# Per-element selected linear layer, residual feed-forward base and routed LoRA experts

A Trainium2 kernel in raw Bass, and a series of changes to it. Each change is traced through the code, then its result is given.

For each batch element the kernel multiplies the input by a weight chosen through `ids`, then applies a base matrix, bias, residual and a routed LoRA product. Operands are split into high and low float32r parts by the scalar and vector queues, and the tensor queue accumulates the high-high, high-low and low-high products in PSUM. The base product is built from column blocks and block sums (`B00` to `T3`) in `x_ps`, `z_ps`, `w_ps` and `v_ps`, with a plain middle strip in `pl_ps`, and the vector queue adds the results into `res` or subtracts them from it. Element 0 has its own path, the following elements run through `element(b)`, partly in `Fori` loops, and the last is written out separately. Counting semaphores such as `x_ps_done`, `x_added` and `stored` order the five queues and the transfers.

## The inputs

The reference program's inputs, by name, type and shape:

~~~text
x: float32 [8, 256, 1024]
itok_B_3_7: int32 [8]
L0_cond_weight: float32 [8, 1024, 1024]
L0_ffn_base_W: float32 [1024, 1024]
L0_ffn_base_b: float32 [1024]
L0_ffn_router_W: float32 [15, 1024]
L0_ffn_router_b: float32 [15]
L0_ffn_A: float32 [8, 16, 1024]
L0_ffn_B: float32 [8, 1024, 16]
L0_ffn_expert_map: int32 [15]
~~~

## The kernel

This version passes the check below. Parts that the changes do not touch are left out, as marked.

~~~python
from contextlib import ExitStack
import concourse.bass as bass
from concourse import mybir
F32 = mybir.dt.float32
F32R = mybir.dt.float32r
I32 = mybir.dt.int32
ALU = mybir.AluOpType
ACT = mybir.ActivationFunctionType
AX = mybir.AxisListType
P = 128
W_SLOTS = 4
F32_CHUNKS = 1
LORA_SCALE = 32.0 / 16.0
WARM_UP = 13
MARK = 3.0e38
SBUF_FROM, SBUF_TO = 16512, 229344
B00, B10, B11, T1, T2, T4, T3 = range(7)
S1, S2, S3 = range(3)
def adaln_ffn_kernel(nc, xT, x, ids, wT, a_t, base_t, b_t, router_t, base_b, router_b, expert_map, out):
    NB, _, KC, T = xT.shape
    OC = wT.shape[1]
    D = KC * P
    NT = T // P
    ER = b_t.shape[0]
    NR = expert_map.shape[0]
    E = (NR + 1) // 2
    R = ER // E
    AR = ER + NR + 1
    KH = KC // 2
    NP = 96
    NH = (D - NP) // 2
    PL = AR + NP
    DH = D // 2
    HALF = NP // 2
    N1, PLAIN, N2 = slice(0, NH), slice(NH, NH + NP), slice(NH + NP, D)
    H1, H2 = slice(0, DH), slice(DH, D)
    AT1, AT2 = slice(0, NH), slice(HALF, DH)
    assert 2 * PL <= 512 and DH <= 512 and OC == 2 * KH and NT == 2 and NB >= 4
    ORDER = [o for j in range(KH) for o in (j, j + KH)]
    PLAIN_ORDER = [*range(KH - 1), *range(KH, KC - 1), KH - 1, KC - 1]
    PIECES = 2
    KP = KC // PIECES
    with ExitStack() as ctx:
        def sem(name):
            return ctx.enter_context(nc.semaphore(name))
        spot = [SBUF_FROM]
        def sb(name, shape, dt=F32, over=None):
            size = 4
            for n in shape[1:]:
                size *= n
            offset = spot[0] if over is None else over
            if over is None:
                spot[0] += (size + 31) // 32 * 32
                assert spot[0] <= SBUF_TO, (name, spot[0])
            return nc.alloc_sbuf_tensor_at(name, shape, dt, offset=offset)
        def split_pair(name, shape):
            hi = sb(name + "_hi", shape, F32R)
            at = spot[0]
            lo = sb(name + "_lo", shape, F32R)
            return sb(name + "_raw", shape, F32, over=at), hi, lo
# ... lines 61 to 115 left out
        def bank(name, shape):
            return ctx.enter_context(nc.psum_tensor(name, shape, F32))
# ... lines 118 to 127 left out
        early_in = [sem(f"early_in{i}") for i in range(OC - W_SLOTS)]
        ar_in = sem("ar_in")
        pl_in = [sem(f"pl_in{h}") for h in range(2)]
        r00_in = sem("r00_in")
        r01_in = sem("r01_in")
        r10_in = sem("r10_in")
        r11_in = sem("r11_in")
        b_in = sem("b_in")
        small_in = sem("small_in")
        bias_in = sem("bias_in")
        res_in = [sem(f"res_in{t}") for t in range(NT)]
        stored = [sem(f"stored{t}") for t in range(NT)]
        stored_first = [sem(f"stored_first{t}") for t in range(NT)]
        x0_hi_done = sem("x0_hi_done")
        x0_lo_done = sem("x0_lo_done")
        x_hi_done = sem("x_hi_done")
        x_lo_done = sem("x_lo_done")
        w_hi_done = sem("w_hi_done")
        w_lo_done = sem("w_lo_done")
        ar_hi_done = sem("ar_hi_done")
        ar_lo_done = sem("ar_lo_done")
        pl_hi_done = sem("pl_hi_done")
        pl_lo_done = sem("pl_lo_done")
        blocks_hi_done = sem("blocks_hi_done")
        blocks_lo_done = sem("blocks_lo_done")
# ... lines 153 to 204 left out
        def w_uses(b, c):
            if isinstance(b, int) and b == 0:
                return 1
            return (OC // W_SLOTS) * b + c // W_SLOTS - (1 if c % W_SLOTS == 0 else 0)
        def split(b, c):
            return OC * b + c - F32_CHUNKS + 1
        def pair(j):
            return slice(j, j + KH + 1, KH)
        def x_adds(b, i):
            return 4 * b + i - 3
        def z_adds(b, i):
            return 2 * b + i - 1
        @block.sync
        def _(sp):
            sp.dma_start(ids_sb[:, :], ids).then_inc(ids_in, 16)
            def adapter(b):
                return sp.value_load(ids_sb[0:1, bass.ds(b, 1)], min_val=0, max_val=wT.shape[0] - 1)
            def load_w(a, c):
                sp.dma_start(w_raw[:, c % W_SLOTS, :, :],
                             wT[bass.ds(a, 1), ORDER[c]].rearrange("a p k o -> (a p) k o")).then_inc(w_in[c % W_SLOTS], 16)
            def load_x(b, first=False):
                for h in range(2):
                    k = slice(h * KH, (h + 1) * KH)
                    src = xT[b, :, k, :] if first else xT[bass.ds(b, 1), :, k, :].rearrange("b p k t -> (b p) k t")
                    sp.dma_start(x_raw[:, k, 1, :], src).then_inc(x_in[h], 16)
            def load_plain(h):
                k = slice(h * KH, (h + 1) * KH)
                sp.dma_start(pl_raw[:, k, AR:PL], base_t[:, k, PLAIN]).then_inc(pl_in[h], 16)
            def load_block(dst, half, cols, landed):
                sp.dma_start(dst, base_t[:, half * KH:(half + 1) * KH, cols]).then_inc(landed, 16)
            def load_res(b, t, first=False):
                if not first:
                    if isinstance(b, int) and b == 1:
                        sp.wait_ge(stored_first[t], 16)
                    else:
                        sp.wait_ge(stored[t], 16 * (b - 1))
                sp.dma_start(res[:, t, :], x[b, t * P:(t + 1) * P, :] if first else
                             x[bass.ds(b, 1), t * P:(t + 1) * P, :].rearrange("b p d -> (b p) d")).then_inc(res_in[t], 16)
            def store(b, t, cols):
                dst = out[b, t * P:(t + 1) * P, cols] if isinstance(b, int) else \
                    out[bass.ds(b, 1), t * P:(t + 1) * P, cols].rearrange("b p d -> (b p) d")
                sp.dma_start(dst, res[:, t, cols]).then_inc(stored[t], 16)
            def store_element(b, last=False):
                sp.wait_ge(z_added, z_adds(b, 2))
                store(b, 0, slice(0, D))
                if last:
                    sp.wait_ge(v_added, b + 1)
                    store(b, 1, H2)
                sp.wait_ge(x_added, x_adds(b, 4))
                store(b, 1, H1 if last else slice(0, D))
            def stage1_loads(b, this, nxt, last=False):
                for c in range(OC):
                    if c + W_SLOTS < OC or (not last and c < W_SLOTS + 2):
                        sp.wait_ge(y_ps_done, OC * b + c + 1)
                        load_w(this if c + W_SLOTS < OC else nxt, (c + W_SLOTS) % OC)
                    if c in (3, 4):
                        load_res(b, c - 3)
            def stage2_moves(b, nxt):
                sp.wait_ge(y_ps_done, OC * b + OC)
                load_x(b + 1)
                sp.wait_ge(w_ps_done, b + 1)
                for c in (2, 3):
                    load_w(nxt, c)
                store_element(b)
            sp.wait_ge(ids_in, 16)
            id0 = adapter(0)
            sp.dma_start(w_raw[:, 0, :, :], wT[bass.ds(id0, 1), 0].rearrange("a p k o -> (a p) k o")).then_inc(w0_in, 16)
            for c in range(1, W_SLOTS):
                load_w(id0, c)
            for i in range(OC - W_SLOTS):
                sp.dma_start(early_raw[i][:, :, :], wT[bass.ds(id0, 1), ORDER[W_SLOTS + i]].rearrange("a p k o -> (a p) k o")).then_inc(early_in[i], 16)
            sp.dma_start(a_raw[:, :, :], a_t).then_inc(ar_in, 16)
            sp.dma_start(router_raw[:, :, :], router_t).then_inc(ar_in, 16)
            for h in range(2):
                load_plain(h)
            load_block(hi_raw[:, :, T4, :], 0, N1, r00_in)
# ... lines 281 to 283 left out
            for src, dst in ((expert_map, map_i), (router_b, router_bias)):
                sp.dma_start(dst[:, :], src.rearrange("(a n) -> a n", a=1).to_broadcast([P, src.shape[0]])).then_inc(small_in, 16)
            sp.dma_start(b_raw[:, :], b_t).then_inc(b_in, 16)
            sp.dma_start(bias[:, :], base_b.rearrange("(a n) -> a n", a=1).to_broadcast([P, D])).then_inc(bias_in, 16)
            sp.wait_ge(y_ps_done, F32_CHUNKS)
            sp.wait_ge(x0_lo_done, PIECES)
            for t in range(NT):
                load_res(0, t, first=True)
            id1 = adapter(1)
            for c in range(W_SLOTS):
                sp.wait_ge(y_ps_done, W_SLOTS + c + 1)
                load_w(id1, c)
            load_x(1, first=True)
            id2 = adapter(2)
            stage1_loads(1, id1, id2)
            with sp.Fori(1, NB - 2) as b:
                nxt, after = adapter(b + 1), adapter(b + 2)
                stage2_moves(b, nxt)
                stage1_loads(b + 1, nxt, after)
            final = adapter(NB - 1)
            stage2_moves(NB - 2, final)
            stage1_loads(NB - 1, final, None, last=True)
            store_element(NB - 1, last=True)
            sp.wait_ge(stored[0], 16 * (NB - 1))
            sp.wait_ge(stored[1], 16 * NB)
        @block.scalar
        def _(act):
            def evacuate(b, c):
                act.wait_ge(y_ps_done, OC * b + c + 1)
                nc.scalar.copy(y_sum[:, ORDER[c], :], y_ps[:, c % 2, T:2 * T]).then_inc(y_part_done, 1)
            def make_y_hi(b, j):
                act.wait_ge(y_sum_done, OC * b + 2 * j + 2)
                nc.scalar.copy(y_hi[:, pair(j), :], y_sum[:, pair(j), :]).then_inc(y_hi_done, 1)
            def adapter_hi(b, c):
                act.wait_ge(w_in[c % W_SLOTS], 16 * w_uses(b, c))
                nc.scalar.copy(w_hi[:, c % W_SLOTS, :, :], w_raw[:, c % W_SLOTS, :, :]).then_inc(w_hi_done, 1)
            def early_hi(c):
                act.wait_ge(early_in[c - W_SLOTS], 16)
                if c - W_SLOTS >= F32_CHUNKS:
                    act.wait_ge(y_ps_done, c - W_SLOTS + 1)
                nc.scalar.copy(w_hi[:, c % W_SLOTS, :, :], early_raw[c - W_SLOTS][:, :, :]).then_inc(w_hi_done, 1)
            def sums_hi(b):
                act.wait_ge(s_done, KH * b)
                nc.scalar.copy(s_hi[:, :, :, :], s_ps[:, :, :].rearrange("p s (j t) -> p s j t", t=P)).then_inc(s_hi_done, 1)
            def ar_part(b):
                act.wait_ge(ar_done, 2 * b + 2)
                nc.scalar.copy(ar_sum[:, :, :], pl_ps[:, :, PL:PL + AR]).then_inc(ar_part_done, 1)
            def make_x_hi(b):
                for h in range(2):
                    k = slice(h * KH, (h + 1) * KH)
                    act.wait_ge(x_in[h], 16 * b)
                    nc.scalar.copy(x_split[:, k, 0, :], x_raw[:, k, 1, :]).then_inc(x_hi_done, 1)
            def fourth_hi(b):
                act.wait_ge(s4_done, b)
                nc.scalar.copy(y_hi[:, 0:KH, P:T], y_sum[:, 0:KH, P:T]).then_inc(s4_hi_done, 1)
            def exponential(b):
                act.wait_ge(shifted, b + 1)
                nc.scalar.activation(prob[:, :, :], shift[:, :, :], ACT.Exp).then_inc(exp_done, 1)
            def make_hwt_hi(b):
                act.wait_ge(hwt_done, b + 1)
                nc.scalar.copy(hwt_hi[:, :, :], v_ps[:, 0:T].rearrange("p (t n) -> p t n", n=P)).then_inc(hwt_hi_done, 1)
            def ar_hi():
                act.wait_ge(ar_in, 32)
                nc.scalar.copy(pl_hi[:, :, 0:ER], a_raw[:, :, :]).then_inc(ar_hi_done, 1)
                nc.scalar.copy(pl_hi[:, :, ER:ER + NR], router_raw[:, :, :]).then_inc(ar_hi_done, 1)
            def plain_hi(h):
                k = slice(h * KH, (h + 1) * KH)
                act.wait_ge(pl_in[h], 16)
                nc.scalar.copy(pl_hi[:, k, AR:PL], pl_raw[:, k, AR:PL]).then_inc(pl_hi_done, 1)
            def block_hi(block_of, src):
                nc.scalar.copy(st_hi[:, :, block_of, :], src).then_inc(blocks_hi_done, 1)
            def element(b, last=False):
                for c in range(OC):
                    if not last or c + 2 < OC:
                        adapter_hi(b, c + 2)
                    evacuate(b, c)
                    if c % 2:
                        make_y_hi(b, c // 2)
                    if isinstance(b, int) and b == 1 and c == 6:
                        act.wait_ge(t4_in, 16)
                        nc.scalar.copy(st_hi[:, :, T4, :], st_raw[:, :, T4, :]).then_inc(t4_hi_done, 1)
                sums_hi(b)
                if isinstance(b, int) and b == 1:
                    act.wait_ge(t3_in, 16)
                    nc.scalar.copy(st_hi[:, :, T3, :], st_raw[:, :, T3, :]).then_inc(t3_hi_done, 1)
                ar_part(b)
                exponential(b)
                if not last:
                    make_x_hi(b + 1)
                make_hwt_hi(b)
                fourth_hi(b)
            act.dma_start(x0_raw[:, :, :], xT[0]).then_inc(x0_in, 16)
            for j in range(PIECES):
                k = slice(j * KP, (j + 1) * KP)
                act.wait_ge(x0_in, 16)
                nc.scalar.copy(x_split[:, k, 0, :], x0_raw[:, k, :]).then_inc(x0_hi_done, 1)
            for c in range(F32_CHUNKS, W_SLOTS):
# ... lines 381 to 383 left out
            for c in range(OC):
# ... lines 385 to 394 left out
                if c == 6:
                    act.wait_ge(r00_in, 16)
                    act.wait_ge(w_lo_done, split(0, OC - 1))
                    block_hi(B00, hi_raw[:, :, T4, :])
            act.wait_ge(r10_in, 16)
            block_hi(B10, st_raw[:, :, T4, :])
            ar_part(0)
            act.wait_ge(t1_done, 1)
            nc.scalar.copy(st_hi[:, :, T1, :], st_raw[:, :, T2, :]).then_inc(t1_hi_done, 1)
            act.wait_ge(r11_in, 16)
            block_hi(B11, st_raw[:, :, T3, :])
            exponential(0)
            act.wait_ge(b_in, 16)
            act.wait_ge(ar_lo_done, 2)
            nc.scalar.copy(b_hi[:, :], b_raw[:, :]).then_inc(b_hi_done, 1)
            make_x_hi(1)
            make_hwt_hi(0)
            for c in (OC, OC + 1):
                adapter_hi(0, c)
            act.wait_ge(t2_in, 16)
            nc.scalar.copy(st_hi[:, :, T2, :], st_raw[:, :, T2, :]).then_inc(t2_hi_done, 1)
            element(1)
            with act.Fori(2, NB - 1) as b:
                element(b)
            element(NB - 1, last=True)
        @block.vector
        def _(dve):
            def adapter_lo(b, c):
                s = c % W_SLOTS
                dve.wait_ge(w_hi_done, split(b, c))
                nc.vector.tensor_tensor(w_lo[:, s, :, :], w_raw[:, s, :, :], w_hi[:, s, :, :], ALU.subtract).then_inc(w_lo_done, 1)
            def early_lo(c):
                dve.wait_ge(w_hi_done, split(0, c))
                dve.wait_ge(y_ps_done, c - W_SLOTS + 1)
                nc.vector.tensor_tensor(w_lo[:, c % W_SLOTS, :, :], early_raw[c - W_SLOTS][:, :, :], w_hi[:, c % W_SLOTS, :, :],
                                        ALU.subtract).then_inc(w_lo_done, 1)
            def make_x_lo(b):
                for h in range(2):
                    k = slice(h * KH, (h + 1) * KH)
                    dve.wait_ge(x_hi_done, 2 * (b - 1) + h + 1)
                    nc.vector.tensor_tensor(x_split[:, k, 1, :], x_raw[:, k, 1, :], x_split[:, k, 0, :],
                                            ALU.subtract).then_inc(x_lo_done, 1)
            def make_y_sum(b, c):
                dve.wait_ge(y_part_done, split(b, c))
                o = ORDER[c]
                nc.vector.tensor_tensor(y_sum[:, o, :], y_ps[:, c % 2, 0:T], y_sum[:, o, :], ALU.add).then_inc(y_sum_done, 1)
            def make_y_lo(b, j):
                dve.wait_ge(y_hi_done, KH * b + j + 1)
                nc.vector.tensor_tensor(y_lo[:, pair(j), :], y_sum[:, pair(j), :], y_hi[:, pair(j), :],
                                        ALU.subtract).then_inc(y_lo_done, 1)
            def sums(b, j):
                y00, y10, y11 = y_sum[:, j, 0:P], y_sum[:, j, P:T], y_sum[:, j + KH, P:T]
                s1, s2, s3 = (s_ps[:, i, j * P:(j + 1) * P] for i in (S1, S2, S3))
                dve.wait_ge(y_sum_done, OC * b + 2 * j + 2)
                nc.vector.tensor_tensor(s1, y10, y11, ALU.subtract).then_inc(s1_done, 1)
                nc.vector.tensor_tensor(s3, y00, y10, ALU.subtract)
                dve.wait_ge(s1_done, KH * (b - 1) + j + 1)
                nc.vector.tensor_tensor(s2, s1, y00, ALU.subtract).then_inc(s_done, 1)
            def sums_lo(b):
                dve.wait_ge(s_hi_done, b)
                nc.vector.tensor_tensor(s_lo[:, :, :, :], s_ps[:, :, :].rearrange("p s (j t) -> p s j t", t=P), s_hi[:, :, :, :],
                                        ALU.subtract).then_inc(s_lo_done, 1)
            def fourth(b):
                dve.wait_ge(ar_done, 2 * b + 1)
                dve.wait_ge(s_lo_done, b)
                nc.vector.tensor_tensor(y_sum[:, 0:KH, P:T], y_hi[:, KH:KC, 0:P], s_hi[:, S2, :, :], ALU.add).then_inc(s4_part_done, 1)
                nc.vector.tensor_tensor(s4_tmp[:, 0:KH, P:T], y_lo[:, KH:KC, 0:P], s_lo[:, S2, :, :], ALU.add).then_inc(s4_part_done, 1)
                dve.wait_ge(s4_part_done, 2 * b)
                nc.vector.tensor_tensor(y_sum[:, 0:KH, P:T], y_sum[:, 0:KH, P:T], s4_tmp[:, 0:KH, P:T], ALU.add).then_inc(s4_done, 1)
            def fourth_lo(b):
                dve.wait_ge(s4_hi_done, b)
                nc.vector.tensor_tensor(y_lo[:, 0:KH, P:T], y_sum[:, 0:KH, P:T], y_hi[:, 0:KH, P:T], ALU.subtract).then_inc(s4_lo_done, 1)
            def per_tile(ap, n):
                return ap.rearrange("p (t n) -> p t n", t=1).to_broadcast([P, NT, n])
# ... lines 469 to 488 left out
            def routing_gates(b):
# ... lines 490 to 501 left out
                nc.vector.reciprocal(inv_sum[:, :], row_sum[:, :]).then_inc(chain_done, 1)
                dve.wait_ge(chain_done, at + 10)
                nc.vector.tensor_reduce(gate[:, :, :], by_expert[:, :, :, :], AX.X, ALU.add).then_inc(gate_done, 1)
                dve.wait_ge(gate_done, 2 * b + 1)
                dve.wait_ge(chain_done, at + 11)
                nc.vector.scalar_tensor_tensor(out=gate_n[:, :, :], in0=gate[:, :, :], scalar=LORA_SCALE,
                                               in1=inv_sum[:, :].rearrange("p (t n) -> p t n", n=1).to_broadcast([P, NT, E]),
# ... lines 509 to 514 left out
            def make_hwt_lo(b):
                dve.wait_ge(hwt_hi_done, b + 1)
                nc.vector.tensor_tensor(hwt_lo[:, :, :], v_ps[:, 0:T].rearrange("p (t n) -> p t n", n=P), hwt_hi[:, :, :],
                                        ALU.subtract).then_inc(hwt_lo_done, 1)
            def add_bias(b, t):
                dve.wait_ge(res_in[t], 16 * (b + 1))
                nc.vector.tensor_tensor(res[:, t, :], res[:, t, :], bias[:, :], ALU.add).then_inc(res_biased, 1)
            def add(t, cols, ps):
                return nc.vector.tensor_tensor(res[:, t, cols], ps, res[:, t, cols], ALU.add)
            def take(t, cols, ps):
                return nc.vector.tensor_tensor(res[:, t, cols], res[:, t, cols], ps, ALU.subtract)
            def add_plain(b):
                dve.wait_ge(ar_done, 2 * b + 2)
                nc.vector.tensor_tensor(res[:, :, PLAIN], pl_ps[:, :, AR:PL], res[:, :, PLAIN], ALU.add).then_inc(pl_part_added, 1)
                dve.wait_ge(pl_part_added, b + 1)
                nc.vector.tensor_tensor(res[:, :, PLAIN], pl_ps[:, :, PL + AR:2 * PL], res[:, :, PLAIN], ALU.add).then_inc(pl_added, 1)
            def stage2(b, last):
                second = isinstance(b, int) and b == 1
                dve.wait_ge(res_biased, 2 * b + 2)
                dve.wait_ge(x_ps_done, x_adds(b, 1))
                add(0, N1, x_ps[:, AT1]).then_inc(x_added, 1)
                routing_gates(b)
                dve.wait_ge(z_ps_done, z_adds(b, 1))
                add(1, N2, z_ps[:, AT2]).then_inc(z_added, 1)
                if second:
                    t3_lo()
                else:
                    fourth(b)
                dve.wait_ge(x_ps_done, x_adds(b, 2))
                take(0, N2, x_ps[:, AT1]).then_inc(x_added, 1)
                make_hwt_lo(b)
                if second:
                    fourth(b)
                fourth_lo(b)
                if not last and not second:
                    make_x_lo(b + 1)
                dve.wait_ge(x_ps_done, x_adds(b, 3))
                dve.wait_ge(z_added, z_adds(b, 1))
                take(1, N2, x_ps[:, AT1]).then_inc(x_added, 1)
                if second:
                    t4_lo()
                    make_x_lo(b + 1)
                add_plain(b)
                dve.wait_ge(pl_added, b + 1)
                dve.wait_ge(w_ps_done, b + 1)
                dve.wait_ge(x_added, x_adds(b, 1))
                add(0, H1, w_ps[:, 0:DH]).then_inc(w_added, 1)
                dve.wait_ge(z_ps_done, z_adds(b, 2))
                dve.wait_ge(x_added, x_adds(b, 2))
                add(0, H2, z_ps[:, 0:DH]).then_inc(z_added, 1)
                dve.wait_ge(v_ps_done, b + 1)
                dve.wait_ge(x_added, x_adds(b, 3))
                add(1, H2, v_ps[:, 0:DH]).then_inc(v_added, 1)
                dve.wait_ge(x_ps_done, x_adds(b, 4))
                add(1, H1, x_ps[:, 0:DH]).then_inc(x_added, 1)
            def ar_lo():
                dve.wait_ge(ar_hi_done, 2)
                nc.vector.tensor_tensor(pl_lo[:, :, 0:ER], a_raw[:, :, :], pl_hi[:, :, 0:ER], ALU.subtract).then_inc(ar_lo_done, 1)
                nc.vector.tensor_tensor(pl_lo[:, :, ER:ER + NR], router_raw[:, :, :], pl_hi[:, :, ER:ER + NR],
                                        ALU.subtract).then_inc(ar_lo_done, 1)
            def plain_lo(h):
                k = slice(h * KH, (h + 1) * KH)
                dve.wait_ge(pl_hi_done, h + 1)
                nc.vector.tensor_tensor(pl_lo[:, k, AR:PL], pl_raw[:, k, AR:PL], pl_hi[:, k, AR:PL], ALU.subtract).then_inc(pl_lo_done, 1)
            def block_lo(n, block_of, src):
                dve.wait_ge(blocks_hi_done, n)
                nc.vector.tensor_tensor(st_lo[:, :, block_of, :], src, st_hi[:, :, block_of, :], ALU.subtract).then_inc(blocks_lo_done, 1)
            r00, r01 = hi_raw[:, :, T4, :], hi_raw[:, :, T3, :]
            r10, r11 = st_raw[:, :, T4, :], st_raw[:, :, T3, :]
            r_t1 = st_raw[:, :, T2, :]
            def block_sum_1():
                dve.wait_ge(r00_in, 16)
                dve.wait_ge(r01_in, 16)
                nc.vector.tensor_tensor(r_t1, r01, r00, ALU.add).then_inc(t1_done, 1)
            def t1_lo():
                dve.wait_ge(t1_hi_done, 1)
                nc.vector.tensor_tensor(st_lo[:, :, T1, :], r_t1, st_hi[:, :, T1, :], ALU.subtract).then_inc(t_lo_done, 1)
            def t2_lo():
                dve.wait_ge(t2_hi_done, 1)
                dve.wait_ge(t4_in, 16)
                nc.vector.tensor_tensor(st_lo[:, :, T2, :], st_raw[:, :, T2, :], st_hi[:, :, T2, :], ALU.subtract).then_inc(t_lo_done, 1)
            def t3_lo():
                dve.wait_ge(t3_hi_done, 1)
                nc.vector.tensor_tensor(st_lo[:, :, T3, :], st_raw[:, :, T3, :], st_hi[:, :, T3, :], ALU.subtract).then_inc(t_lo_done, 1)
            def t4_lo():
                dve.wait_ge(t4_hi_done, 1)
                nc.vector.tensor_tensor(st_lo[:, :, T4, :], st_raw[:, :, T4, :], st_hi[:, :, T4, :], ALU.subtract).then_inc(t_lo_done, 1)
            def element(b, last=False):
                second = isinstance(b, int) and b == 1
                dve.wait_ge(z_added, z_adds(b, 0))
                dve.wait_ge(w_added, b)
                dve.wait_ge(v_added, b)
                for c in range(OC):
                    if not last or c + 2 < OC:
                        adapter_lo(b, c + 2)
                    make_y_sum(b, c)
                    if c % 2:
                        sums(b, c // 2)
                        dve.wait_ge(s_done, KH * (b - 1) + c // 2 + 1)
                        make_y_lo(b, c // 2)
                    if second and c == 0:
                        t2_lo()
                    if c == 6:
                        add_bias(b, 0)
                add_bias(b, 1)
                sums_lo(b)
                routing_logits(b)
                stage2(b, last)
# ... lines 623 to 681 left out
        def _(pe):
            def stage1_chunk(b, c):
                s = c % W_SLOTS
                pe.wait_ge(w_lo_done, split(b, c))
                pe.wait_ge(y_sum_done, OC * b + c - 1)
                for k in range(KC):
                    nc.tensor.matmul(y_ps[:, c % 2, :], w_hi[:, s, k, :], x_split[:, k, :, :].rearrange("p s t -> p (s t)"),
                                     start=(k == 0), stop=False)
                    mm = nc.tensor.matmul(y_ps[:, c % 2, 0:T], w_lo[:, s, k, :], x_split[:, k, 0, :], start=False, stop=(k == KC - 1))
                mm.then_inc(y_ps_done, 1)
            def stage1_float32(c):
                if c > 0:
                    pe.wait_ge(w_in[c], 16)
                for k in range(KC):
                    if c == 0 and k == 0:
                        pe.wait_ge(w0_in, 16)
                    if c == 0 and k == 0:
                        pe.wait_ge(x0_in, 16)
                    mm = nc.tensor.matmul(y_ps[:, c, 0:T], w_raw[:, c, k, :], x0_raw[:, k, :], start=(k == 0), stop=(k == KC - 1))
                mm.then_inc(y_ps_done, 1)
            def plain(b, first=False):
                for t, part in ((1, 0), (0, 0), (1, 1), (0, 1)):
                    for k in PLAIN_ORDER[:KC - 2] if part == 0 else PLAIN_ORDER[KC - 2:]:
                        if first and t == 1 and k in (0, KH):
                            pe.wait_ge(pl_lo_done, k // KH + 1)
                        if t == 1 and k < KH:
                            pe.wait_ge(y_lo_done, KH * b + k + 1)
                        hi, lo = (y[:, k, t * P:(t + 1) * P] for y in (y_hi, y_lo))
                        nc.tensor.matmul(pl_ps[:, t, 0:2 * PL], hi, pl_split[:, k, :, :].rearrange("p s n -> p (s n)"), start=(k == 0), stop=False)
                        mm = nc.tensor.matmul(pl_ps[:, t, 0:PL], lo, pl_split[:, k, 0, :], start=False, stop=(k == KC - 1))
                    if part:
                        mm.then_inc(ar_done, 1)
            def product(ps, y_block, block_of, begins=True, at=AT1):
                dst = ps[:, at]
                hi, lo = y_block
                for j in range(KH):
                    nc.tensor.matmul(dst, hi(j), st_hi[:, j, block_of, :], start=begins and j == 0, stop=False, skip_group_check=not begins)
                    nc.tensor.matmul(dst, hi(j), st_lo[:, j, block_of, :], start=False, stop=False, skip_group_check=not begins)
                    mm = nc.tensor.matmul(dst, lo(j), st_hi[:, j, block_of, :], start=False, stop=(j == KH - 1),
                                          skip_group_check=not begins)
                return mm
            def y_block(half, t):
                return [(lambda j, y=y: y[:, half * KH + j, t * P:(t + 1) * P]) for y in (y_hi, y_lo)]
            def s_block(i):
                return [(lambda j, s=s: s[:, i, j, :]) for s in (s_hi, s_lo)]
            def lora_b(t, ps, cols, begins=False):
                dst = ps[:, 0:DH]
                skip = not begins
                nc.tensor.matmul(dst, hwt_hi[:, t, :], b_hi[:, cols], start=begins, stop=False, skip_group_check=skip)
                nc.tensor.matmul(dst, hwt_hi[:, t, :], b_lo[:, cols], start=False, stop=False, skip_group_check=skip)
                return nc.tensor.matmul(dst, hwt_lo[:, t, :], b_hi[:, cols], start=False, stop=True, skip_group_check=skip)
            def transposes():
                for t in range(NT):
                    mm = nc.tensor.matmul(v_ps[:, t * P:(t + 1) * P], hw[:, t, :], ident[:, :], is_transpose=True,
                                          start=(t == 0), stop=True, skip_group_check=True)
                mm.then_inc(hwt_done, 1)
            def first_stage2():
                pe.wait_ge(pad_done, 2)
                pe.wait_ge(ar_lo_done, 2)
                plain(0, first=True)
                pe.wait_ge(blocks_lo_done, 1)
                product(w_ps, y_block(0, 0), B00).then_inc(p1_done, 1)
                product(x_ps, y_block(0, 1), B00).then_inc(p1_done, 1)
                pe.wait_ge(blocks_lo_done, 2)
                pe.wait_ge(p1_added, 1)
                product(w_ps, y_block(1, 0), B10, begins=False)
                pe.wait_ge(p1_added, 2)
                product(x_ps, y_block(1, 1), B10, begins=False)
                pe.wait_ge(t_lo_done, 1)
                product(z_ps, y_block(0, 0), T1, at=AT2)
                pe.wait_ge(hw_done, 1)
                transposes()
                pe.wait_ge(blocks_lo_done, 3)
                product(z_ps, y_block(1, 0), B11, begins=False, at=AT2)
                pe.wait_ge(b_lo_done, 1)
                pe.wait_ge(hwt_lo_done, 1)
                lora_b(0, w_ps, H1).then_inc(w_ps_done, 1)
                lora_b(0, z_ps, H2).then_inc(z_ps_done, 1)
                lora_b(1, x_ps, H1).then_inc(x_ps_done, 1)
                product(v_ps, y_block(0, 1), T1, at=AT2)
                product(v_ps, y_block(1, 1), B11, begins=False, at=AT2)
                lora_b(1, v_ps, H2).then_inc(v_ps_done, 1)
            def stage2(b):
                pe.wait_ge(pl_added, b)
                plain(b)
                pe.wait_ge(x_added, x_adds(b, 0))
                product(x_ps, y_block(0, 0), B00).then_inc(x_ps_done, 1)
                pe.wait_ge(s_lo_done, b)
                pe.wait_ge(z_added, z_adds(b, 0))
                product(z_ps, s_block(S1), T1, at=AT2).then_inc(z_ps_done, 1)
                pe.wait_ge(t_lo_done, 2)
                pe.wait_ge(x_added, x_adds(b, 1))
                product(x_ps, s_block(S2), T2, begins=False).then_inc(x_ps_done, 1)
                pe.wait_ge(hw_done, b + 1)
                pe.wait_ge(v_added, b)
                transposes()
                pe.wait_ge(w_added, b)
                product(w_ps, y_block(1, 0), B10)
                pe.wait_ge(t_lo_done, 3)
                pe.wait_ge(x_added, x_adds(b, 2))
                product(x_ps, s_block(S3), T3, begins=False).then_inc(x_ps_done, 1)
                pe.wait_ge(z_added, z_adds(b, 1))
                pe.wait_ge(s4_lo_done, b)
                product(z_ps, y_block(0, 1), B11, begins=False, at=AT2)
                pe.wait_ge(hwt_lo_done, b + 1)
                lora_b(0, w_ps, H1).then_inc(w_ps_done, 1)
                lora_b(0, z_ps, H2).then_inc(z_ps_done, 1)
                lora_b(1, v_ps, H2, begins=True).then_inc(v_ps_done, 1)
                pe.wait_ge(t_lo_done, 4)
                pe.wait_ge(x_added, x_adds(b, 3))
                product(x_ps, y_block(1, 1), T4, begins=False)
                lora_b(1, x_ps, H1).then_inc(x_ps_done, 1)
            def element(b):
                pe.wait_ge(x_lo_done, 2 * b)
                for c in range(OC):
                    stage1_chunk(b, c)
                stage2(b)
            pe.wait_ge(ident_done, 2)
            for i in range(WARM_UP):
                nc.tensor.matmul(v_ps[:, 0:P], ident[:, :], ident[:, :], start=True, stop=True)
            for c in range(F32_CHUNKS):
                stage1_float32(c)
            pe.wait_ge(x0_lo_done, PIECES)
            for c in range(F32_CHUNKS, OC):
                stage1_chunk(0, c)
            first_stage2()
            with pe.Fori(1, NB - 1) as b:
                element(b)
            element(NB - 1)
        @block.gpsimd
        def _(pool):
            nc.gpsimd.memset(ident[:, :], 0.0).then_inc(ident_done, 1)
            pool.wait_ge(ident_done, 1)
            nc.gpsimd.affine_select(out=ident[:, :], in_=ident[:, :], compare_op=ALU.not_equal, fill=1.0, base=0,
                                    pattern=[[-1, P]], channel_multiplier=1).then_inc(ident_done, 1)
            nc.gpsimd.memset(pl_hi[:, :, AR - 1:AR].bitcast(F32), 0.0).then_inc(pad_done, 1)
            nc.gpsimd.memset(pl_lo[:, :, AR - 1:AR].bitcast(F32), 0.0).then_inc(pad_done, 1)
            def add_block(dst, src, landed):
                pool.dma_start(dst, src, accum_op=ALU.add).then_inc(landed, 16)
            pool.wait_ge(small_in, 32)
            nc.gpsimd.tensor_copy(map_f[:, :], map_i[:, :]).then_inc(mask_done, 1)
            pool.wait_ge(mask_done, 1)
            for e in range(E):
                nc.gpsimd.tensor_scalar(expert_mask[:, e, :], map_f[:, :], float(e), None, ALU.is_equal).then_inc(mask_done, 1)
            pool.wait_ge(t_lo_done, 1)
            add_block(st_raw[:, :, T2, :], base_t[:, KH:KC, N2], t2_in)
            pool.wait_ge(blocks_lo_done, 3)
            add_block(st_raw[:, :, T3, :], base_t[:, 0:KH, N2], t3_in)
            pool.wait_ge(t2_in, 16)
            add_block(st_raw[:, :, T4, :], st_raw[:, :, T2, :], t4_in)
            pool.wait_ge(z_added, 1)
            pool.dma_start(out[0, 0:P, :], res[:, 0, :]).then_inc(stored_first[0], 16)
            pool.wait_ge(v_added, 1)
            pool.dma_start(out[0, P:T, :], res[:, 1, :]).then_inc(stored_first[1], 16)
def kernel(x, itok_B_3_7, L0_cond_weight, L0_ffn_base_W, L0_ffn_base_b, L0_ffn_router_W, L0_ffn_router_b,
           L0_ffn_A, L0_ffn_B, L0_ffn_expert_map):
# ... lines 838 to 841 left out
    NB, T, D = x.shape
    NA = L0_cond_weight.shape[0]
    E, R, _ = L0_ffn_A.shape
    NR = L0_ffn_router_W.shape[0]
    KC = D // P
# ... lines 847 to 861 left out
    args = [nc.dram_tensor(f"in_{name}", v.shape, mybir.dt.from_np(v.dtype), kind="ExternalInput").ap() for name, v in arrays.items()]
    args.append(nc.dram_tensor("out", (NB, T, D), F32, kind="ExternalOutput").ap())
# ... lines 864 to 867 left out
~~~

## The check

Each version is built for the chip and then run in the instruction-level simulator with its race detector on. The run must end, and the outputs must be finite and agree with the reference within bounds. A version can fail by a data race (a PSUM bank conflict among them), a semaphore race, a deadlock, NaN or inf, wrong values, a read of memory that it has not written, or a refusal by the build. The simulator fills memory that was never written with NaN and refuses most reads of bytes that still belong to an earlier tile.

## Change 1, to the kernel above

~~~diff
--- before.py
+++ after.py
@@ -34,6 +34,7 @@
     HALF = NP // 2
     N1, PLAIN, N2 = slice(0, NH), slice(NH, NH + NP), slice(NH + NP, D)
     H1, H2 = slice(0, DH), slice(DH, D)
+    LAST = slice(0, DH // 2), slice(DH // 2, DH)
     AT1, AT2 = slice(0, NH), slice(HALF, DH)
     assert 2 * PL <= 512 and DH <= 512 and OC == 2 * KH and NT == 2 and NB >= 4
     ORDER = [o for j in range(KH) for o in (j, j + KH)]
@@ -250,8 +251,12 @@
                 if last:
                     sp.wait_ge(v_added, b + 1)
                     store(b, 1, H2)
-                sp.wait_ge(x_added, x_adds(b, 4))
-                store(b, 1, H1 if last else slice(0, D))
+                    for i, cols in enumerate(LAST):
+                        sp.wait_ge(x_added, x_adds(b, 4 + i))
+                        store(b, 1, cols)
+                else:
+                    sp.wait_ge(x_added, x_adds(b, 4))
+                    store(b, 1, slice(0, D))
             def stage1_loads(b, this, nxt, last=False):
                 for c in range(OC):
                     if c + W_SLOTS < OC or (not last and c < W_SLOTS + 2):
@@ -565,8 +570,9 @@
                 dve.wait_ge(v_ps_done, b + 1)
                 dve.wait_ge(x_added, x_adds(b, 3))
                 add(1, H2, v_ps[:, 0:DH]).then_inc(v_added, 1)
-                dve.wait_ge(x_ps_done, x_adds(b, 4))
-                add(1, H1, x_ps[:, 0:DH]).then_inc(x_added, 1)
+                for i, cols in enumerate(LAST if last else (H1,)):
+                    dve.wait_ge(x_ps_done, x_adds(b, 4 + i))
+                    add(1, cols, x_ps[:, cols]).then_inc(x_added, 1)
             def ar_lo():
                 dve.wait_ge(ar_hi_done, 2)
                 nc.vector.tensor_tensor(pl_lo[:, :, 0:ER], a_raw[:, :, :], pl_hi[:, :, 0:ER], ALU.subtract).then_inc(ar_lo_done, 1)
@@ -724,8 +730,8 @@
                 return [(lambda j, y=y: y[:, half * KH + j, t * P:(t + 1) * P]) for y in (y_hi, y_lo)]
             def s_block(i):
                 return [(lambda j, s=s: s[:, i, j, :]) for s in (s_hi, s_lo)]
-            def lora_b(t, ps, cols, begins=False):
-                dst = ps[:, 0:DH]
+            def lora_b(t, ps, cols, begins=False, at=slice(0, DH)):
+                dst = ps[:, at]
                 skip = not begins
                 nc.tensor.matmul(dst, hwt_hi[:, t, :], b_hi[:, cols], start=begins, stop=False, skip_group_check=skip)
                 nc.tensor.matmul(dst, hwt_hi[:, t, :], b_lo[:, cols], start=False, stop=False, skip_group_check=skip)
@@ -761,7 +767,7 @@
                 product(v_ps, y_block(0, 1), T1, at=AT2)
                 product(v_ps, y_block(1, 1), B11, begins=False, at=AT2)
                 lora_b(1, v_ps, H2).then_inc(v_ps_done, 1)
-            def stage2(b):
+            def stage2(b, last=False):
                 pe.wait_ge(pl_added, b)
                 plain(b)
                 pe.wait_ge(x_added, x_adds(b, 0))
@@ -790,12 +796,13 @@
                 pe.wait_ge(t_lo_done, 4)
                 pe.wait_ge(x_added, x_adds(b, 3))
                 product(x_ps, y_block(1, 1), T4, begins=False)
-                lora_b(1, x_ps, H1).then_inc(x_ps_done, 1)
-            def element(b):
+                for cols in LAST if last else (H1,):
+                    lora_b(1, x_ps, cols, at=cols).then_inc(x_ps_done, 1)
+            def element(b, last=False):
                 pe.wait_ge(x_lo_done, 2 * b)
                 for c in range(OC):
                     stage1_chunk(b, c)
-                stage2(b)
+                stage2(b, last)
             pe.wait_ge(ident_done, 2)
             for i in range(WARM_UP):
                 nc.tensor.matmul(v_ps[:, 0:P], ident[:, :], ident[:, :], start=True, stop=True)
@@ -807,7 +814,7 @@
             first_stage2()
             with pe.Fori(1, NB - 1) as b:
                 element(b)
-            element(NB - 1)
+            element(NB - 1, last=True)
         @block.gpsimd
         def _(pool):
             nc.gpsimd.memset(ident[:, :], 0.0).then_inc(ident_done, 1)
~~~

For the last element, the change splits the closing work on `H1` of tile 1 (the `lora_b` product into `x_ps`, the vector add and the store) into the two column halves of `LAST`. Two things are to be checked: whether the final wait on `stored[1]` covers every store that raises it, and whether the add reading one half of `x_ps` stays apart from matmuls writing the other.

`store(b, 1, ...)` raises `stored[1]` by 16; element 0 uses `stored_first[1]`. Elements 1 to NB-2 issue one such store each and the last now issues three, `H2` and the two slices of `LAST`. That makes 16*(NB+1) against the unchanged wait for `16 * NB`, which can pass with one store in flight. This is a fault, but that wait stands behind both closing adds.

On the tensor queue, `for cols in LAST if last else (H1,)` issues two groups of three matmuls with no wait between them. The first group raises `x_ps_done` to 4b+1, the second to 4b+2. The vector add of the first half waits for `x_adds(b, 4)`, which is 4b+1, so the second group may still be writing while it reads. In other elements each of the three matmuls writes columns 0 to DH, so both halves share one bank. The Trainium skill's page "PSUM — Partial Sum Buffer" states that two engines on one bank and quadrant collide even at disjoint columns, reads included. The add races with the matmuls.

Verdict: it fails with a data race.

Result: the version failed with a data race.

~~~text
PsumBankConflict: PSUM bank conflict (core 0): DVE READ(x_ps) and the earlier PE WRITE(x_ps) both use PSUM bank 4, partitions 0-31, and nothing orders them: the earlier instruction is PE instruction #2084 and engine DVE is only synchronized with PE instructions through #2081. Two engines may not access one 2048-byte PSUM bank within the same 32-partition quadrant at the same time, reads included and whether or not their bytes overlap (here partitions 0-127 on PE and 0-127 on DVE): the bank is one single-ported RAM per partition and the hardware does not arbitrate. On trn2 the NEFF runs to completion and NRT reports TRAINIUM_NC_ERROR_TYPE_PSUM_COLLISION (NRT_EXEC_COMPLETED_WITH_ERR, code 1004), a colliding read can return corrupted data and a colliding Activation or DVE write is mostly dropped; measured for every pairing of a PE write, an Activation read or write and a DVE read or write in one block, clean across quadrants and across banks. Order the two with a semaphore wait, or put them on different banks. (neuron-cc's scheduler fences such pairs, in a pass concourse does not run; Tile serializes the accesses to each PSUM bank.)
[cut]
~~~

## Change 2, to the kernel above

~~~diff
--- before.py
+++ after.py
@@ -34,6 +34,7 @@
     HALF = NP // 2
     N1, PLAIN, N2 = slice(0, NH), slice(NH, NH + NP), slice(NH + NP, D)
     H1, H2 = slice(0, DH), slice(DH, D)
+    CUT1, CUT2 = slice(0, P), slice(P, DH)
     AT1, AT2 = slice(0, NH), slice(HALF, DH)
     assert 2 * PL <= 512 and DH <= 512 and OC == 2 * KH and NT == 2 and NB >= 4
     ORDER = [o for j in range(KH) for o in (j, j + KH)]
@@ -250,8 +251,11 @@
                 if last:
                     sp.wait_ge(v_added, b + 1)
                     store(b, 1, H2)
-                sp.wait_ge(x_added, x_adds(b, 4))
-                store(b, 1, H1 if last else slice(0, D))
+                    sp.wait_ge(x_added, x_adds(b, 5))
+                    store(b, 1, CUT1)
+                else:
+                    sp.wait_ge(x_added, x_adds(b, 4))
+                    store(b, 1, slice(0, D))
             def stage1_loads(b, this, nxt, last=False):
                 for c in range(OC):
                     if c + W_SLOTS < OC or (not last and c < W_SLOTS + 2):
@@ -417,6 +421,8 @@
             with act.Fori(2, NB - 1) as b:
                 element(b)
             element(NB - 1, last=True)
+            act.wait_ge(x_added, x_adds(NB - 1, 4))
+            act.dma_start(out[NB - 1, P:T, CUT2], res[:, 1, CUT2]).then_inc(stored[1], 16)
         @block.vector
         def _(dve):
             def adapter_lo(b, c):
@@ -567,6 +573,10 @@
                 add(1, H2, v_ps[:, 0:DH]).then_inc(v_added, 1)
                 dve.wait_ge(x_ps_done, x_adds(b, 4))
                 add(1, H1, x_ps[:, 0:DH]).then_inc(x_added, 1)
+                if last:
+                    dve.wait_ge(w_ps_done, b + 2)
+                    dve.wait_ge(x_added, x_adds(b, 4))
+                    add(1, CUT1, w_ps[:, CUT1]).then_inc(x_added, 1)
             def ar_lo():
                 dve.wait_ge(ar_hi_done, 2)
                 nc.vector.tensor_tensor(pl_lo[:, :, 0:ER], a_raw[:, :, :], pl_hi[:, :, 0:ER], ALU.subtract).then_inc(ar_lo_done, 1)
@@ -725,7 +735,7 @@
             def s_block(i):
                 return [(lambda j, s=s: s[:, i, j, :]) for s in (s_hi, s_lo)]
             def lora_b(t, ps, cols, begins=False):
-                dst = ps[:, 0:DH]
+                dst = ps[:, cols if cols in (CUT1, CUT2) else H1]
                 skip = not begins
                 nc.tensor.matmul(dst, hwt_hi[:, t, :], b_hi[:, cols], start=begins, stop=False, skip_group_check=skip)
                 nc.tensor.matmul(dst, hwt_hi[:, t, :], b_lo[:, cols], start=False, stop=False, skip_group_check=skip)
@@ -761,7 +771,7 @@
                 product(v_ps, y_block(0, 1), T1, at=AT2)
                 product(v_ps, y_block(1, 1), B11, begins=False, at=AT2)
                 lora_b(1, v_ps, H2).then_inc(v_ps_done, 1)
-            def stage2(b):
+            def stage2(b, last=False):
                 pe.wait_ge(pl_added, b)
                 plain(b)
                 pe.wait_ge(x_added, x_adds(b, 0))
@@ -789,13 +799,20 @@
                 lora_b(1, v_ps, H2, begins=True).then_inc(v_ps_done, 1)
                 pe.wait_ge(t_lo_done, 4)
                 pe.wait_ge(x_added, x_adds(b, 3))
-                product(x_ps, y_block(1, 1), T4, begins=False)
-                lora_b(1, x_ps, H1).then_inc(x_ps_done, 1)
-            def element(b):
+                if last:
+                    lora_b(1, x_ps, CUT2)
+                mm = product(x_ps, y_block(1, 1), T4, begins=False)
+                if last:
+                    mm.then_inc(x_ps_done, 1)
+                    pe.wait_ge(w_added, b + 1)
+                    lora_b(1, w_ps, CUT1, begins=True).then_inc(w_ps_done, 1)
+                else:
+                    lora_b(1, x_ps, H1).then_inc(x_ps_done, 1)
+            def element(b, last=False):
                 pe.wait_ge(x_lo_done, 2 * b)
                 for c in range(OC):
                     stage1_chunk(b, c)
-                stage2(b)
+                stage2(b, last)
             pe.wait_ge(ident_done, 2)
             for i in range(WARM_UP):
                 nc.tensor.matmul(v_ps[:, 0:P], ident[:, :], ident[:, :], start=True, stop=True)
@@ -807,7 +824,7 @@
             first_stage2()
             with pe.Fori(1, NB - 1) as b:
                 element(b)
-            element(NB - 1)
+            element(NB - 1, last=True)
         @block.gpsimd
         def _(pool):
             nc.gpsimd.memset(ident[:, :], 0.0).then_inc(ident_done, 1)
~~~

For the last element, the change moves the `CUT1` part of tile 1's closing `lora_b` into `w_ps`, adds it separately, and stores `CUT2` from the scalar queue. Two things are to be checked: whether `w_ps` and `x_ps` together hold each term of `H1` exactly once when added, and whether the final wait on `stored[1]` counts every store that raises it.

`lora_b(1, x_ps, CUT2)` adds its term to columns P to DH of `x_ps`, and the `T4` product follows over `AT1`. The product's last matmul raises `x_ps_done`, and matmuls complete in program order by the Trainium skill's page "TensorE: Matmul & The Clock Gate". The `CUT1` term starts fresh in `w_ps` after `w_added` b+1, once the old contents are in `res`. The vector queue adds `x_ps` over `H1`, then, at `w_ps_done` b+2, `w_ps` over `CUT1`. Each term enters once.

`stored[1]` gets NB-2 stores from elements 1 to NB-2, then `H2` and `CUT1` from the sync queue and `CUT2` from the scalar queue: 16*(NB+1) in all. The last line waits for `16 * NB`. With `H2` the count is 16*(NB-1), and either remaining store can supply the missing 16. Nothing orders their completions; the skill's page "DMA: Bandwidth & Descriptors" says that transfers in flight on one semaphore can fill each other's count. The wait can pass with a store unfinished: a semaphore race.

Verdict: it fails with a semaphore race.

Result: the version failed with a semaphore race.

~~~text
SemaphoreRace: SP (I-2364) waits for semaphore $126 stored1 >= 128, which can be met by SP (I-458) (incremented it to 112), Activation (I-746) (incremented it to 128) and also by Activation (I-746) (incremented it to 128), SP (I-460) (incremented it to 144): on hardware the wait may pass after either.
~~~

## Change 3, to the kernel above

~~~diff
--- before.py
+++ after.py
@@ -252,20 +252,22 @@
                     store(b, 1, H2)
                 sp.wait_ge(x_added, x_adds(b, 4))
                 store(b, 1, H1 if last else slice(0, D))
-            def stage1_loads(b, this, nxt, last=False):
+            def element(b, last=False):
+                this = adapter(b)
+                nxt = None if last else adapter(b + 1)
                 for c in range(OC):
                     if c + W_SLOTS < OC or (not last and c < W_SLOTS + 2):
                         sp.wait_ge(y_ps_done, OC * b + c + 1)
                         load_w(this if c + W_SLOTS < OC else nxt, (c + W_SLOTS) % OC)
                     if c in (3, 4):
                         load_res(b, c - 3)
-            def stage2_moves(b, nxt):
-                sp.wait_ge(y_ps_done, OC * b + OC)
-                load_x(b + 1)
-                sp.wait_ge(w_ps_done, b + 1)
-                for c in (2, 3):
-                    load_w(nxt, c)
-                store_element(b)
+                if not last:
+                    sp.wait_ge(y_ps_done, OC * b + OC)
+                    load_x(b + 1)
+                    sp.wait_ge(w_ps_done, b + 1)
+                    for c in (2, 3):
+                        load_w(nxt, c)
+                store_element(b, last)
             sp.wait_ge(ids_in, 16)
             id0 = adapter(0)
             sp.dma_start(w_raw[:, 0, :, :], wT[bass.ds(id0, 1), 0].rearrange("a p k o -> (a p) k o")).then_inc(w0_in, 16)
@@ -294,16 +296,10 @@
                 sp.wait_ge(y_ps_done, W_SLOTS + c + 1)
                 load_w(id1, c)
             load_x(1, first=True)
-            id2 = adapter(2)
-            stage1_loads(1, id1, id2)
-            with sp.Fori(1, NB - 2) as b:
-                nxt, after = adapter(b + 1), adapter(b + 2)
-                stage2_moves(b, nxt)
-                stage1_loads(b + 1, nxt, after)
-            final = adapter(NB - 1)
-            stage2_moves(NB - 2, final)
-            stage1_loads(NB - 1, final, None, last=True)
-            store_element(NB - 1, last=True)
+            element(1)
+            with sp.Fori(2, NB - 1) as b:
+                element(b)
+            element(NB - 1, last=True)
             sp.wait_ge(stored[0], 16 * (NB - 1))
             sp.wait_ge(stored[1], 16 * NB)
         @block.scalar
~~~

The change merges `stage1_loads` and `stage2_moves` of the sync queue into one `element` function, which reads its own adapter ids, and runs its loop from element 2. Two things are to be checked: whether the loads, stores and waits keep a workable order with the right adapter across iterations, and whether `load_res` waits on the right count of `stored_first` or `stored` for each `b`.

`element(1)`, `sp.Fori(2, NB - 1)` and `element(NB - 1, last=True)` run each element from 1 on once, ascending. The `c == 6` steps and `DH <= 512` make OC 8. Steps 0 to 3 load chunks 4 to 7 with `this`, steps 4 and 5 load chunks 0 and 1 with `nxt`, and chunks 2 and 3 follow with `nxt`; `adapter(b + 1)` is the next element's `this`. Every reload waits for the `y_ps_done` count of the chunk that last used its slot. `load_x(b + 1)` and the next four chunks precede `store_element(b)`, whose waits need only element b's adds, and both `load_res(b, ...)` come before `load_x(b + 1)`. No circle arises. In the last element `not last` keeps `nxt` unused.

`load_res` for the integer 1 waits for `stored_first[t]` 16, raised by element 0's pool stores. Here the loop variable is no int, so it waits for `16 * (b - 1)`: one store per tile from elements 1 to b-1. NB-1 is at least 3 and takes the same branch. The final counts, NB-1 stores of tile 0 and NB of tile 1, match their waits.

Verdict: it passes the check.

Result: the version passed the check.
